# A change to a kernel

A Trainium2 kernel in raw Bass. Each change is traced through the code before it is run; then its result is given, and at the end why.

## The inputs

From the reference program:

~~~python
kernel_name = 'mk_decoder_postln_d1_seqx_r4_461b4e'
~~~

The reference program's inputs, by name, type and shape:

~~~text
x: float32 [8, 256, 256]
ctx_1024: float32 [8, 256, 256]
L0_attn_diff: float32 [4, 256, 256]
L0_attn_h_in_proj_w: float32 [1024, 256]
L0_attn_h_conv_w: float32 [512, 4]
L0_attn_h_conv_b: float32 [512]
L0_attn_h_x_proj_w: float32 [48, 512]
L0_attn_h_dt_proj_w: float32 [512, 16]
L0_attn_h_dt_proj_b: float32 [512]
L0_attn_h_A_log: float32 [512, 16]
L0_attn_h_D_param: float32 [512]
L0_attn_h_out_proj_w: float32 [256, 512]
L0_attn_d_in_proj_w: float32 [1024, 256]
L0_attn_d_conv_w: float32 [512, 4]
L0_attn_d_conv_b: float32 [512]
L0_attn_d_x_proj_w: float32 [48, 512]
L0_attn_d_dt_proj_w: float32 [512, 16]
L0_attn_d_dt_proj_b: float32 [512]
L0_attn_d_A_log: float32 [512, 16]
L0_attn_d_D_param: float32 [512]
L0_attn_d_out_proj_w: float32 [256, 512]
L0_xattn_Wq: float32 [256, 256]
L0_xattn_bq: float32 [256]
L0_xattn_Wk: float32 [256, 256]
L0_xattn_bk: float32 [256]
L0_xattn_Wv: float32 [256, 256]
L0_xattn_bv: float32 [256]
L0_xattn_Wo: float32 [256, 256]
L0_xattn_bo: float32 [256]
L0_xattn_W1: float32 [256, 1024]
L0_xattn_b1: float32 [1024]
L0_xattn_W2: float32 [1024, 256]
L0_xattn_b2: float32 [256]
L0_xattn_ln1_g: float32 [256]
L0_xattn_ln1_b: float32 [256]
L0_xattn_ln2_g: float32 [256]
L0_xattn_ln2_b: float32 [256]
L0_ffn_router_w: float32 [160, 256]
L0_ffn_expert_bias: float32 [160]
L0_ffn_w_gate: float32 [160, 128, 256]
L0_ffn_w_down: float32 [160, 256, 128]
L0_ffn_w_gate_shared: float32 [128, 256]
L0_ffn_w_down_shared: float32 [256, 128]
~~~

## The kernel

This version passes the check below. Parts that the changes do not touch are left out, as marked.

~~~python
import concourse.bass as bass
from concourse import mybir
from contextlib import ExitStack
import numpy as np
FP32 = mybir.dt.float32
BF16 = mybir.dt.bfloat16
I32 = mybir.dt.int32
U8 = mybir.dt.uint8
U32 = mybir.dt.uint32
ACT = mybir.ActivationFunctionType
ALU = mybir.AluOpType
AX = mybir.AxisListType
P = 128
NB, T, D = 8, 256, 256
NT = NB * T
KD = D // P
QT = T // P
DI = 512
NC = DI // P
NS = 16
R = 16
TAPS = 4
# ... lines 23 to 36 left out
NTILE = NT // P
# ... lines 38 to 57 left out
NY = 4
# ... lines 59 to 63 left out
        self.sem, self.per = sem, per
    def at(self, b, c, due=False):
        v = b * self.per + c
        return (not isinstance(v, int) or v > 0) if due else v
def decoder_kernel(nc, a, out):
    ctx = ExitStack()
    with ctx:
# ... lines 71 to 74 left out
        def sig(name, per=1):
            return Sig(ctx.enter_context(nc.semaphore(name)), per)
        acc_dram = nc.dram_tensor("acc_dram", (NT, D), FP32, kind="Internal").ap()
        bc_dram = nc.dram_tensor("bc_dram", (NB, 2, NS * T), FP32, kind="Internal").ap()
# ... lines 79 to 82 left out
        w_in = sb("w_in", [P, KD, 2 * DI])
        w_conv = sb("w_conv", [P, NC, TAPS])
        w_tap = sb("w_tap", [P, NC * TAPS, P])
# ... lines 86 to 107 left out
        ident = sb("ident", [P, P])
        earlier = sb("earlier", [P, P], BF16)
        ones = sb("ones", [P, P], BF16)
        pairs = sb("pairs", [P, NTILE * TOPK])
# ... lines 112 to 131 left out
        proj_f = sig("proj_f", 9)
# ... lines 133 to 144 left out
        inflow_d = sig("inflow_d", NTAU)
        scan_d = sig("scan_d", NTAU)
        scan_go = sig("scan_go", NTAU)
        outflow_d = sig("outflow_d", NTAU)
        sum_d = sig("sum_d", NTAU)
        y_du = sig("y_du", NC)
        y_d = sig("y_d", NC)
        q_in, c_in, res_in = sig("q_in", 16), sig("c_in", 16), sig("res_in", 16)
        v_f, v_c, kT_f, kT_c = sig("v_f"), sig("v_c"), sig("kT_f"), sig("kT_c")
        out_f, r0_d = sig("out_f"), sig("r0_d")
        x1T_f, x1T_c, qT_f, qT_c = sig("x1T_f"), sig("x1T_c"), sig("qT_f"), sig("qT_c")
        sco_f, max_d, p_d = sig("sco_f"), sig("max_d"), sig("p_d")
        pT_f, pT_c = sig("pT_f"), sig("pT_c")
        vo_f, vo_c = sig("vo_f", 2), sig("vo_c", 2)
        rsum_d, mg_f, mg_c = sig("rsum_d"), sig("mg_f"), sig("mg_c")
        x2aT_f, x2aT_c, h_f, h_c = sig("x2aT_f"), sig("x2aT_c"), sig("h_f", 4), sig("h_c", 4)
        ff_f, ff_c = sig("ff_f"), sig("ff_c")
        stat1 = [sig(f"stat1_{i}", QT) for i in range(4)]
        stat2 = [sig(f"stat2_{i}") for i in range(4)]
        root_d = [sig(f"root_d{i}", 4) for i in range(4)]
        norm_d = [sig(f"norm_d{i}") for i in range(4)]
        base_d = sig("base_d", 2)
        aff1_d = sig("aff1_d", 3)
        aff2_d = sig("aff2_d")
        res_d = sig("res_d")
        x2T_f, x2T_c = sig("x2T_f"), sig("x2T_c")
        lg_f, lg_c, lg_e, cnt_f = sig("lg_f"), sig("lg_c"), sig("lg_e"), sig("cnt_f")
        sh_f, sh_c, hs_d, so_f, acc_d = sig("sh_f"), sig("sh_c"), sig("hs_d"), sig("so_f"), sig("acc_d")
        acc_st = sig("acc_st", 16)
        pick = sig("pick", 14)
        mask_d, cum_f, cum_c, msum_d = sig("mask_d"), sig("cum_f"), sig("cum_c"), sig("msum_d")
        addr = sig("addr", 4)
        addr_d = sig("addr_d")
        ranked = sig("ranked")
        scat = sig("scat", 16 * QT * TOPK)
        settled, far_d = sig("settled"), sig("far_d")
# ... lines 181 to 187 stand in the diff
        hT = sb("hT", [P, KF, T])
        th = sb("th", [P, NC, T])
        u = [sb(f"u{i}", [P, NC, T]) for i in range(2)]
        sz = [sb(f"sz{i}", [P, NC, T]) for i in range(2)]
        dl = [sb(f"dl{i}", [P, NC, T]) for i in range(2)]
        du = [sb(f"du{i}", [P, NC, T]) for i in range(2)]
        xdb = sb("xdb", [XP, T])
        bc_all = sb("bc_all", [P, NG, 2 * SG * T])
        bc = [bc_all[:, i, :].rearrange("p (a n t) -> p a n t", a=2, n=SG) for i in range(NG)]
        inf_all = sb("inf_all", [P, NI, SG, T])
        inf = [inf_all[:, i, :, :] for i in range(NI)]
        hb_all = sb("hb_all", [P, NH, SG, T])
        hb = [hb_all[:, i, :, :] for i in range(NH)]
        x1 = [sb(f"x1_{i}", [P, QT, D]) for i in range(2)]
        aT = sb("aT", [P, KD, T])
        fT = sb("fT", [P, KD, T])
        qT = sb("qT", [P, KD, T])
        kT = sb("kT", [P, KD, T])
        vv = sb("vv", [P, QT, D])
        pe_ = aT
        base2 = sb("base2", [P, QT, D])
        x2a = sb("x2a", [P, QT, D])
        x2 = [x2e[i][:, :, 0:D] for i in range(2)]
        hs = sb("hs", [P, T])
        acc = sb("acc", [P, QT, D])
        stats = sb("stats", [P, 4, QT, 6])
        mv = sb("mv", [P, 4, QT, 2])
        ve = sb("ve", [P, 4, QT])
        rs = sb("rs", [P, 4, QT])
        off = sb("off", [P, 4, QT])
        nmx = sb("nmx", [P, QT])
        ssum = sb("ssum", [P, QT])
        rsum = sb("rsum", [P, QT])
        key = sb("key", [P, QT, NE])
        rep = sb("rep", [P, QT, NE])
        msk_b = sb("msk_b", [P, QT, NE], BF16)
        cum = sb("cum", [P, QT, NE])
        hth = cum[:, :, :].rearrange("p q e -> p (q e)")[:, 0:T]
        iota_i = [cum[:, q, :].bitcast(I32) for q in range(2)]
        pairs_i = key[:, 0, 0:NTILE * TOPK].bitcast(I32)
        top = sb("top", [P, QT, TOPK])
        ti = sb("ti", [P, QT, TOPK], U32)
        pr = sb("pr", [P, QT, TOPK])
        psm = sb("psm", [P, QT])
        ad_f = sb("ad_f", [P, QT, TOPK])
        ad_i = [sb(f"ad_i{i}", [P, QT, TOPK], I32) for i in range(2)]
        hth_l = sz[0][:, 0, :]
        st_l = sz[0][:, 1, 0:72].rearrange("p (n w) -> p n w", w=6)
        mv_l = sz[0][:, 1, 72:96].rearrange("p (n w) -> p n w", w=2)
        rs_l = sz[0][:, 1, 96:108]
        eps_l = sz[0][:, 1, 110:111]
        ad_7 = sz[0][:, 1, 112:128].bitcast(I32).rearrange("p (q k) -> p q k", q=QT)
        x2a_7, base2_7 = dl[0][:, 0:2, :], dl[0][:, 2:4, :]
        x2aT_6, x2aT_7, x2T_7 = du[0][:, 0:2, :], du[0][:, 2:4, :], du[0][:, 0:2, :]
# ... lines 242 to 247 stand in the diff
            return bank[:, :].rearrange("p (c t) -> p c t", c=2)
        def states(tile):
            return tile[:, :].rearrange("p (n t) -> p n t", n=SG)
        def exists(b):
            return not isinstance(b, int) or 0 <= b < NB
        FIRST_CROWDED = NEAR // T
        def crowded(b):
            return isinstance(b, int) and b >= FIRST_CROWDED
        def tile_at(s, p, t):
            if t < 0:
                return s - 1, 1 - p, t + NTAU
            if t >= NTAU:
                return s + 1, 1 - p, t - NTAU
            return s, p, t
        FIRST_TURN = -2
        L5, L6, L7 = NB - 3, NB - 2, NB - 1
        DA0 = [DA[0][:, 0:512], DA[0][:, 512:1024]]
        DA1 = [DA[1][:, 0:512], DA[1][:, 512:1024]]
        A7 = DA0
        H6 = [PB, QA]
        RAW = {L5: QF, L6: PB, L7: PB}
        HOMED = {L5: DA1[1], L6: QA, L7: QA}
        lifted = sz[0][:, 2, 0:P // 2].bitcast(BF16)
        def step(q, k):
            return QT * k + q + 1
        def step23(b, q, k):
            return step(q, k) if b == L6 else 10 * QT + 10 * q + k + 1
        def rows_half(q):
            return slice(q * P, (q + 1) * P)
        def two(ap):
            return ap.rearrange("p (c t) -> p c t", c=2)
        def front_sync(sp):
            for dst, src in ((w_in, "w_in"), (w_conv, "conv_w"), (b_conv, "conv_b"), (w_xp, "w_xp"),
                             (w_dt, "w_dt"), (b_dt, "dt_b"), (a_neg, "A_log"), (d_par, "D")):
                sp.dma_start(whole(dst), a[src]).then_inc(w_mamba.sem, 16)
            def x_load(b):
                if proj_f.at(b - 1, 6, True):
                    sp.wait_ge(proj_f.sem, proj_f.at(b - 1, 9 if b == 1 else 6))
                sp.sem_inc(tick, 1)
                sp.dma_start(xt[:, :, :], a["xT"][:, :, bass.ts(b, T)]).then_inc(xt_in.sem, 16)
            def bc_out(b):
                sp.wait_ge(xdb_c.sem, xdb_c.at(b, 1))
                sp.sem_inc(tick, 1)
                sp.dma_start(bc_dram[b].rearrange("a (n t) -> (a n) t", n=NS), xdb[2 * R:XP, :]).then_inc(bc_w.sem, 16)
            def bc_load(b, g):
                if g == 0:
                    sp.wait_ge(bc_w.sem, bc_w.at(b, 16))
                    sp.sem_inc(tick, 1)
                if outflow_d.at(b - 1, NTAU - NG + g + 1, True):
                    sp.wait_ge(outflow_d.sem, outflow_d.at(b - 1, NTAU - NG + g + 1))
                src = bc_dram[b][:, g * SG * T:(g + 1) * SG * T]
                sp.sem_inc(tick, 1)
                sp.dma_start(bc[g][:, :, :, :].rearrange("p a n t -> p a (n t)"),
                             src.unsqueeze(0).broadcast_to([P, 2, SG * T])).then_inc(bc_in[g].sem, 16)
            def q_load(b):
                if v_f.at(b - 1, 1, True):
                    sp.wait_ge(v_f.sem, v_f.at(b - 1, 1))
                sp.sem_inc(tick, 1)
                sp.dma_start(ct[:, :, :], a["cT"][:, :, bass.ts(b, T)]).then_inc(q_in.sem, 16)
            def c_load(b):
                if x2aT_f.at(b - 1, 1, True):
                    sp.wait_ge(x2aT_f.sem, x2aT_f.at(b - 1, 1))
                if aff1_d.at(b - 1, 3, True):
                    sp.wait_ge(aff1_d.sem, aff1_d.at(b - 1, 3))
                sp.sem_inc(tick, 1)
                sp.dma_start(x2a[:, :, :], a["c"][bass.ts(b, T), :].rearrange("(q p) d -> p q d", p=P)).then_inc(c_in.sem, 16)
            def residual_load(b, p):
                if res_d.at(b - 2, 1, True):
                    sp.wait_ge(res_d.sem, res_d.at(b - 2, 1))
                sp.sem_inc(tick, 1)
                sp.dma_start(x1[p][:, :, :], a["x"][bass.ts(b, T), :].rearrange("(q p) d -> p q d", p=P)).then_inc(res_in.sem, 16)
            def acc_store(b):
                sp.wait_ge(acc_d.sem, acc_d.at(b, 1))
                sp.sem_inc(tick, 1)
                sp.dma_start(acc_dram[bass.ts(b, T), :].rearrange("(q p) d -> p q d", p=P), acc[:, :, :]).then_inc(acc_st.sem, 16)
            x_load(0)
            for dst, src in ((w_out, "w_out"), (w_q, "w_q"), (w_k, "w_k"), (w_v, "w_v"), (w_o, "w_o"), (b_q, "b_q"),
                             (b_k, "b_k"), (w_1, "w_1"), (b_1, "b_1"), (w_2, "w_2"), (w_r, "w_r"),
                             (ws_g, "ws_g"), (ws_d, "ws_d")):
                sp.dma_start(whole(dst), a[src]).then_inc(w_rest.sem, 16)
            for i in range(7):
                sp.dma_start(rows[:, i, :], a[ROWS[i]].unsqueeze(0).broadcast_to([P, D])).then_inc(w_rest.sem, 16)
            sp.dma_start(b_r[:, :], a["b_r"].unsqueeze(0).broadcast_to([P, NE])).then_inc(w_rest.sem, 16)
            def turn(s, p):
                if exists(s - 1):
                    c_load(s - 1)
                if s == L7:
                    last_c_load()
                if exists(s):
                    q_load(s)
                if exists(s + 1):
                    bc_out(s + 1)
                if exists(s + 2) and s > -1:
                    x_load(s + 2)
                if exists(s):
                    residual_load(s, p)
                if exists(s + 1):
                    for g in range(NG):
                        bc_load(s + 1, g)
                if s == -1:
# ... lines 348 to 359 stand in the diff
            g = nc.gpsimd
            g.memset(ident[:, :], 0.0).then_inc(k_pool.sem, 1)
            g.memset(earlier[:, :], 1.0).then_inc(k_pool.sem, 1)
            g.memset(ones[:, :], 1.0).then_inc(k_pool.sem, 1)
            g.memset(xin[:, :, 0:TAPS - 1], 0.0).then_inc(k_pool.sem, 1)
            g.memset(m_sum[:, :], 0.0).then_inc(k_pool.sem, 1)
            g.memset(m_half[:, :], -0.5).then_inc(k_pool.sem, 1)
            g.memset(zeros[:, :], 0.0).then_inc(k_pool.sem, 1)
            g.iota(iota_i[0], pattern=[[NEAR, NE]], base=0, channel_multiplier=0).then_inc(k_pool.sem, 1)
            g.iota(iota_i[1], pattern=[[-NEAR, NE]], base=LIM - REST - NEAR, channel_multiplier=0).then_inc(k_pool.sem, 1)
            g.memset(jump[:, :], 0.0).then_inc(k_pool.sem, 1)
            g.memset(one_f[:, :], 1.0).then_inc(k_pool.sem, 1)
            g.iota(pairs_i, pattern=[[P * TOPK, NTILE], [1, TOPK]], base=0, channel_multiplier=TOPK).then_inc(k_pool.sem, 1)
            g.iota(jn_i[:, :], pattern=[[1, 3]], base=0, channel_multiplier=3).then_inc(k_pool.sem, 1)
            g.iota(row_i[:, :], pattern=[[1, 1]], base=0, channel_multiplier=1).then_inc(k_pool.sem, 1)
            pool.wait_ge(k_pool.sem, 14)
            g.affine_select(out=ident[:, :], in_=ident[:, :], compare_op=ALU.not_equal, fill=1.0, base=0,
                            pattern=[[-1, P]], channel_multiplier=1).then_inc(k_pool.sem, 1)
            g.affine_select(out=earlier[:, :], in_=earlier[:, :], compare_op=ALU.is_gt, fill=0.0, base=0,
                            pattern=[[1, P]], channel_multiplier=-1).then_inc(k_pool.sem, 1)
            def inflow(b, p, t):
                gr, c = t % NG, t // NG
                if t == 0:
                    pool.wait_ge(du_d.sem, du_d.at(b, 1))
                if c == 0:
                    pool.wait_ge(bc_in[gr].sem, bc_in[gr].at(b, 16))
                if scan_go.at(b, t - 1, True):
                    pool.wait_ge(scan_go.sem, scan_go.at(b, t - 1))
                    pool.sem_inc(tick, 1)
                if scan_d.at(b, t - NI + 1, True):
                    pool.wait_ge(scan_d.sem, scan_d.at(b, t - NI + 1))
                g.tensor_tensor(inf[(b * NTAU + t) % NI][:, :, :], bc[gr][:, 0, :, :],
                                du[p][:, c, :].unsqueeze(1).to_broadcast([P, SG, T]), ALU.mult).then_inc(inflow_d.sem, 1)
            def ln_root(b, i):
                pool.wait_ge(stat2[i].sem, stat2[i].at(b, 1))
                pool.sem_inc(tick, 1)
# ... lines 396 to 403 left out
            def base_twice(b):
                if isinstance(b, int) and b == 0:
                    pool.wait_ge(w_rest.sem, 16 * 21)
                pool.wait_ge(c_in.sem, c_in.at(b, 16))
# ... lines 408 to 429 left out
            def scatter(b, p, c):
                if c == 0:
                    pool.wait_ge(addr_d.sem, addr_d.at(b, 1))
                    pool.sem_inc(tick, 1)
                q, k = c // TOPK, c % TOPK
                g.indirect_dma_start(xe_dram, bass.IndirectOffsetOnAxis(ap=ad_i[b % 2][:, q, k:k + 1], axis=0),
                                     x2e[p][:, q, :].bitcast(I32), None).then_inc(scat.sem, 16)
            def settle(b):
                pool.wait_ge(scat.sem, scat.at(b, 16 * QT * TOPK))
                pool.sem_inc(settled.sem, 1)
            pool.sem_inc(settled.sem, 1)
# ... lines 441 to 485 left out
                    inflow(s, p, 12)
                    inflow(s, p, 13)
                if exists(s - 3):
                    scatter(s - 3, 1 - p, 3)
                if exists(s - 2):
                    ln_root(s - 2, 2)
                if exists(s - 1):
                    x1_offset(s - 1, 1 - p)
                if exists(s - 2):
                    ln2_affine(s - 2, p)
                if exists(s - 3):
                    scatter(s - 3, 1 - p, 4)
                    scatter(s - 3, 1 - p, 5)
                if exists(s - 2):
                    ln_root(s - 2, 3)
                if exists(s - 1):
                    ln_root(s - 1, 1)
                if exists(s):
                    inflow(s, p, 14)
                    inflow(s, p, 15)
                if exists(s + 1):
                    inflow(s + 1, 1 - p, 0)
                if exists(s - 3):
                    scatter(s - 3, 1 - p, 6)
                if exists(s + 1):
                    inflow(s + 1, 1 - p, 1)
                if exists(s - 1):
                    ln1_affine(s - 1)
                if exists(s - 3):
                    scatter(s - 3, 1 - p, 7)
                if s == 2:
                    pool.wait_ge(blank.sem, blank.at(4, 0))
            def last_scatter(b, c):
                if c == 0:
                    pool.wait_ge(addr_d.sem, addr_d.at(b, 1))
                    pool.sem_inc(tick, 1)
                q, k = c // TOPK, c % TOPK
# ... lines 523 to 529 stand in the diff
                pool.wait_ge(stat1[0].sem, stat1[0].at(L7, step(1, 4)))
                g.tensor_tensor(x2a_7, x2a_7, x1[1][:, :, :], ALU.add).then_inc(base_d.sem, 1)
            def last_x1_offset():
                pool.wait_ge(x1T_f.sem, x1T_f.at(L7, QT))
                pool.wait_ge(base_d.sem, base_d.at(L7, 2))
                g.tensor_tensor(x1[1][:, :, :], x1[1][:, :, :], row(BB2), ALU.add).then_inc(aff2_d.sem, 1)
            def last_base2():
                pool.wait_ge(stat1[1].sem, stat1[1].at(L7, step(1, 6)))
                g.tensor_tensor(base2_7, x2a_7, row(B2), ALU.add).then_inc(aff1_d.sem, 1)
            def tail():
                base2_(L6)
                last_twice()
                for c in range(NSOON, QT * TOPK):
                    scatter(NB - 4, 0, c)
                settle(NB - 4)
                last_base_x1()
                last_x1_offset()
                for c in range(QT * TOPK):
                    last_scatter(L5, c)
                    if c == 9:
                        last_base2()
                for c in range(QT * TOPK):
                    last_scatter(L6, c)
                for c in range(QT * TOPK):
                    last_scatter(L7, c)
            for s_ in range(FIRST_TURN, NB):
                turn(s_, s_ % 2)
            tail()
            pool.wait_ge(scat.sem, scat.at(NB - 1, 16 * QT * TOPK))
        def front_scalar(act):
            s = nc.scalar
            def x_in(b, f):
                act.wait_ge(proj_f.sem, proj_f.at(b, f + 1))
                if dl_d.at(b - 1, 1, True):
                    act.wait_ge(dl_d.sem, dl_d.at(b - 1, 1))
                if isinstance(b, int) and b == 0:
                    act.wait_ge(k_pool.sem, 16)
                s.activation(xin[:, 2 * f:2 * f + 2, TAPS - 1:], pair(PB), ACT.Copy).then_inc(proj_c.sem, 1)
            def conv_out(b, p, f):
                act.wait_ge(proj_f.sem, proj_f.at(b, f + 3))
# ... lines 570 to 575 left out
            def z_in(b, p, f):
                if f == 0 and y_d.at(b - 2, NC, True):
                    act.wait_ge(y_d.sem, y_d.at(b - 2, NC))
                act.wait_ge(proj_f.sem, proj_f.at(b, f + 5))
# ... lines 580 to 586 left out
            def x_proj(b, p):
                act.wait_ge(proj_f.sem, proj_f.at(b, 7))
                if proj_f.at(b - 1, 9, True):
                    act.wait_ge(proj_f.sem, proj_f.at(b - 1, 9))
# ... lines 591 to 593 left out
            def dt_proj(b, p, f):
# ... lines 595 to 597 left out
                act.wait_ge(proj_f.sem, proj_f.at(b, 8 + f))
# ... lines 599 to 626 left out
            def copy_out(b, filled, bank, dst, done):
                act.wait_ge(filled.sem, filled.at(b, 1))
                s.activation(dst[:, :, :], pair(bank), ACT.Copy).then_inc(done.sem, 1)
# ... lines 630 to 686 left out
            for c in range(NC):
                for k in range(TAPS):
                    ins = s.activation(w_tap[:, c * TAPS + k, :], ident[:, :], ACT.Copy, scale=w_conv[:, c, k:k + 1])
            ins.then_inc(k_tap.sem, 1)
            def first_batch():
                FB = [PB, QA]
                for f in range(2):
                    act.wait_ge(proj_f.sem, f + 1)
                    s.activation(xin[:, 2 * f:2 * f + 2, TAPS - 1:], pair(FB[f]), ACT.Copy).then_inc(proj_c.sem, 1)
                for f in range(2):
                    act.wait_ge(proj_f.sem, f + 3)
# ... lines 698 to 704 left out
                act.wait_ge(proj_f.sem, 5)
                s.activation(xdb[:, :], PB[0:XP, 0:T], ACT.Copy).then_inc(xdb_c.sem, 1)
                for f in range(2):
                    act.wait_ge(proj_f.sem, f + 6)
# ... lines 709 to 714 left out
                for f in range(2):
                    act.wait_ge(proj_f.sem, f + 8)
# ... lines 717 to 822 left out
            def last_eps():
                s.activation(eps_l, zeros[:, 0:1], ACT.Copy, bias=LN_EPS).then_inc(k_tap.sem, 1)
                s.activation(lifted, ident[:, :], ACT.Copy, scale=float(LIFT)).then_inc(k_tap.sem, 1)
# ... lines 826 to 854 left out
            def x2T6_out():
                act.wait_ge(x2T_f.sem, x2T_f.at(L6, 1))
                act.wait_ge(sh_f.sem, sh_f.at(L5, 1))
# ... lines 858 to 884 left out
            def tail():
                chosen_exp(L5)
# ... lines 887 to 890 left out
                last_shared(L5)
# ... lines 892 to 925 left out
            for s_ in range(FIRST_TURN, NB):
                turn(s_, s_ % 2)
            tail()
        def front_tensor(pe):
            mm, tr = nc.tensor.matmul, nc.tensor.transpose
            def in_proj(b, f):
# ... lines 932 to 940 left out
                for i in range(2):
                    c = 2 * f + i
                    for k in range(KD):
                        ins = mm(pair(PB)[:, i, :], w_in[:, k, c * P:(c + 1) * P], xt[:, k, :],
                                 start=k == 0, stop=k == KD - 1)
                ins.then_inc(proj_f.sem, 1)
            def conv_(b, f):
                pe.wait_ge(proj_c.sem, proj_c.at(b, f + 2))
                for i in range(2):
                    c = 2 * f + i
                    for k in range(TAPS):
                        ins = mm(pair(PB)[:, i, :], w_tap[:, c * TAPS + k, :], xin[:, c, k:k + T], start=k == 0, stop=k == TAPS - 1)
                ins.then_inc(proj_f.sem, 1)
            def x_proj(b, p):
# ... lines 955 to 958 left out
                ins.then_inc(proj_f.sem, 1)
            def dt_proj(b, f):
# ... lines 961 to 967 left out
                ins.then_inc(proj_f.sem, 1)
            def sum_(b, t):
# ... lines 970 to 974 left out
                for n in range(SG):
                    ins = mm(Y[:, 0:T], ident[:, :], hb[t % NH][:, n, :],
# ... lines 977 to 988 left out
            def turned(src, bank, filled):
                for q in range(QT):
                    for k in range(KD):
                        ins = tr(pair(bank)[:, k, q * P:(q + 1) * P], src[:, q, k * P:(k + 1) * P], ident[:, :])
# ... lines 993 to 1019 left out
            def vo_turned():
                pe.wait_ge(w_rest.sem, 16 * 21)
                for k in range(KD):
                    for c in range(KD):
                        tr(pair(QA)[:, k, c * P:(c + 1) * P], w_v[:, c, k * P:(k + 1) * P], ident[:, :])
                for k in range(KD):
                    ins = tr(QF[:, k * P:(k + 1) * P], rows[:, BV, k * P:(k + 1) * P], ident[:, :])
                ins.then_inc(vo_f.sem, 1)
            def vo():
# ... lines 1029 to 1034 left out
                mm(QF[:, 0:D], ident[:, :], rows[:, BO, :], start=False, stop=True).then_inc(vo_f.sem, 1)
            def k_(b):
                if isinstance(b, int) and b == 0:
                    pe.wait_ge(w_rest.sem, 16 * 21)
                pe.wait_ge(q_in.sem, q_in.at(b, 16))
# ... lines 1040 to 1109 left out
            def crowded_rank(b):
                raw, homed = RAW[b], HOMED[b]
                total = raw[:, QT * NE:(QT + 1) * NE]
                if b == L5:
                    pe.wait_ge(lg_c.sem, lg_c.at(L5, 1))
# ... lines 1115 to 1121 left out
                mm(homed[:, 0:NE], ident[:, :], home[:, :], start=True, stop=False)
# ... lines 1123 to 1134 left out
                for q in range(QT):
                    at = slice(q * NE, (q + 1) * NE)
                    if q > 0:
                        mm(homed[:, at], ident[:, :], home[:, :], start=True, stop=False)
# ... lines 1139 to 1144 left out
            def first_batch():
                FB = [PB, QA]
                def projected(bank, half):
                    for i in range(2):
                        c = 2 * half + i
                        for k in range(KD):
                            ins = mm(pair(bank)[:, i, :], w_in[:, k, c * P:(c + 1) * P], xt[:, k, :], start=k == 0, stop=k == KD - 1)
                    ins.then_inc(proj_f.sem, 1)
# ... lines 1153 to 1157 left out
                for f in range(2):
                    pe.wait_ge(proj_c.sem, f + 1)
                    for i in range(2):
                        c = 2 * f + i
                        for k in range(TAPS):
                            ins = mm(pair(FB[f])[:, i, :], w_tap[:, c * TAPS + k, :], xin[:, c, k:k + T], start=k == 0, stop=k == TAPS - 1)
                    ins.then_inc(proj_f.sem, 1)
# ... lines 1165 to 1168 left out
                ins.then_inc(proj_f.sem, 1)
                pe.wait_ge(xdb_c.sem, 1)
                for f in range(2):
# ... lines 1172 to 1174 left out
                    ins.then_inc(proj_f.sem, 1)
# ... lines 1176 to 1283 left out
            def turned7(q, src, filled):
                for k in range(KD):
                    ins = tr(A7[q][:, k * P:(k + 1) * P], src[:, q, k * P:(k + 1) * P], ident[:, :])
# ... lines 1287 to 1308 left out
            def x2aT7(q):
                pe.wait_ge(stat1[1].sem, stat1[1].at(L7, step(q, 6)))
                turned7(q, x2a_7, x2aT_f)
            def ffn1_7(f):
                pe.wait_ge(x2aT_c.sem, x2aT_c.at(L7, QT))
                if f < 2:
                    pe.wait_ge(cum_c.sem, cum_c.at(L5, 1))
# ... lines 1316 to 1330 left out
            def last_router(b, q):
                at = slice(q * NE, (q + 1) * NE)
                if q == 0:
                    if b == L6:
                        pe.wait_ge(cum_c.sem, cum_c.at(L5, 1))
                    else:
                        pe.wait_ge(pick.sem, pick.at(L6, 6))
                mm(QF[:, at], ident[:, :], b_r[:, :], start=True, stop=False)
# ... lines 1339 to 1347 left out
            def x2aT6():
                pe.wait_ge(aff1_d.sem, aff1_d.at(L6, 2))
                pe.wait_ge(mg_c.sem, mg_c.at(L6, 1))
                for q in range(QT):
                    for k in range(KD):
                        ins = tr(two(QA)[:, k, rows_half(q)], x2a[:, q, k * P:(k + 1) * P], ident[:, :])
# ... lines 1354 to 1371 left out
            def x2T6():
                pe.wait_ge(stat1[2].sem, stat1[2].at(L6, step23(L6, 1, 9)))
                for q in range(QT):
                    for k in range(KD):
                        ins = tr(two(QA)[:, k, rows_half(q)], x2[0][:, q, k * P:(k + 1) * P], ident[:, :])
                ins.then_inc(x2T_f.sem, 1)
            def last_shared(b, src):
                if b == L5:
# ... lines 1380 to 1392 left out
            def tail():
# ... lines 1394 to 1402 left out
                last_shared(L5, fT)
                x1T7(0)
                crowded_rank(L5)
# ... lines 1406 to 1416 left out
                last_shared_out(L5)
# ... lines 1418 to 1438 left out
            for s_ in range(FIRST_TURN, NB):
                turn(s_, s_ % 2)
            tail()
        def front_vector(dve):
# ... lines 1443 to 1449 left out
            dve.sem_inc(ranked.sem, 1)
            dve.sem_inc(msum_d.sem, 1)
# ... lines 1452 to 1464 left out
            def scan(b, t):
                dve.wait_ge(decay_d.sem, decay_d.at(b, t + 1))
                dve.wait_ge(inflow_d.sem, inflow_d.at(b, t + 1))
                dve.sem_inc(scan_go.sem, 1)
# ... lines 1469 to 1489 left out
            def moments(i, src, b):
# ... lines 1491 to 1493 left out
                dve.sem_inc(tick, 1)
# ... lines 1495 to 1537 left out
            def shared_out(b, p):
                dve.wait_ge(so_f.sem, so_f.at(b, 1))
                if acc_st.at(b - 1, 16, True):
                    dve.wait_ge(acc_st.sem, acc_st.at(b - 1, 16))
                dve.wait_ge(norm_d[3].sem, norm_d[3].at(b, 1))
                v.tensor_tensor(acc[:, :, :], pair(QA), x2[p], ALU.add).then_inc(acc_d.sem, 1)
            def choose(b, lg):
                dve.wait_ge(lg_c.sem, lg_c.at(b, 1))
                dve.sem_inc(tick, 1)
                for q in range(QT):
                    v.max(top[:, q, :], lg[:, q, :]).then_inc(pick.sem, 1)
                for q in range(QT):
                    dve.wait_ge(pick.sem, pick.at(b, q + 1))
                    dve.sem_inc(tick, 1)
# ... lines 1552 to 1554 left out
            def weigh(b, rows_, lg):
# ... lines 1556 to 1564 left out
                v.tensor_copy(rows_[:, :, P0:], pairs[:, bass.ds(b * w8, w8)].rearrange("p (q k) -> p q k", q=QT)).then_inc(pick.sem, 1)
# ... lines 1566 to 1578 left out
            def address(b):
# ... lines 1580 to 1583 left out
                dve.sem_inc(ranked.sem, 1)
# ... lines 1585 to 1592 left out
            def crowded_address(b):
                raw, homed = RAW[b], HOMED[b]
                total = raw[:, QT * NE:(QT + 1) * NE]
                n = b - L5
                if b == L5:
# ... lines 1598 to 1624 left out
                if b < L7:
                    dve.wait_ge(addr.sem, addr.at(L5, 3 * n + 1))
                    v.tensor_tensor(m_sum[:, :], m_sum[:, :], msk_b[:, 1, :], ALU.add).then_inc(msum_d.sem, 1)
                dve.wait_ge(addr.sem, addr.at(L5, 3 * n + (3 if b < L7 else 2)))
# ... lines 1629 to 1731 left out
            def ln1_last():
# ... lines 1733 to 1737 left out
                for q in range(QT):
                    dve.wait_ge(st.sem, st.at(L7, step(q, 0)))
                    dve.wait_ge(mg_f.sem, mg_f.at(L7, q + 1))
                    v.scalar_tensor_tensor(x2a_7[:, q, :], A7[q][:, 0:D], rsum[:, q:q + 1], x2a_7[:, q, :],
                                           ALU.mult, ALU.add).then_inc(st.sem, 1)
                for q in range(QT):
                    dve.wait_ge(st.sem, st.at(L7, step(q, 1)))
                    v.bn_stats(st_l[:, QT + q, :], x2a_7[:, q, :]).then_inc(st.sem, 1)
# ... lines 1746 to 1748 left out
                for q in range(QT):
                    dve.wait_ge(st.sem, st.at(L7, step(q, 3)))
                    v.scalar_tensor_tensor(x2a_7[:, q, :], x2a_7[:, q, :], mv_l[:, QT + q, 0:1], rows[:, G1, :],
# ... lines 1752 to 1755 left out
                for q in range(QT):
                    dve.wait_ge(st.sem, st.at(L7, step(q, 5)))
                    v.scalar_tensor_tensor(x2a_7[:, q, :], x2a_7[:, q, :], rs_l[:, QT + q:QT + q + 1], rows[:, B1, :],
# ... lines 1759 to 1808 left out
            def last_shared_out(b):
                dve.wait_ge(so_f.sem, so_f.at(b, 1))
                dve.wait_ge(acc_st.sem, acc_st.at(b - 1, 16))
                if b == L5:
                    dve.wait_ge(norm_d[3].sem, norm_d[3].at(b, 1))
                v.tensor_tensor(acc[:, :, :], pair(Y), rows_of[b][:, :, 0:D], ALU.add).then_inc(acc_d.sem, 1)
            def tail():
                logits = QF[:, 0:QT * NE].rearrange("p (q e) -> p q e", q=QT)
                router(L5)
                choose(L5, key)
                y(L7, 1, 3)
                weigh(L5, rows_of[L5], key)
                ln0_last()
                last_shared(L5)
                softmax_last(0)
                softmax_last(1)
                crowded_address(L5)
                ln1_last()
                ln23_last(L6, (0, 1))
                last_shared_out(L5)
# ... lines 1829 to 1840 left out
            for s_ in range(FIRST_TURN, NB):
# ... lines 1842 to 1853 left out
        inf_flat = inf_all[:, :, :, :].rearrange("p i n t -> p (i n t)")
# ... lines 1855 to 1882 left out
        xg_all = inf_flat[:, 0:UNROLL * XW].rearrange("p (s c) -> p s c", c=XW)
# ... lines 1884 to 1912 left out
        def experts_sync(sp):
            last = last_filled(sp)
            sp.dma_start(way_dram.rearrange("(p c) f -> p c f", p=BJ), way[:, :, :]).then_inc(tab_w.sem, 16)
            sp.dma_start(blk_dram.rearrange("f (p c) -> p f c", p=BJ), blk_i[:, :, :]).then_inc(tab_w.sem, 16)
            sp.wait_ge(tab_w.sem, 32)
            sp.dma_start(tabs[:, :], way_dram.rearrange("j f -> (j f)").unsqueeze(0)).then_inc(tabs_in.sem, 16)
            sp.dma_start(tab[:, :], blk_dram.rearrange("f j -> (f j)").unsqueeze(0).broadcast_to([P, 3 * NBLK])).then_inc(tab_in.sem, 16)
            sp.wait_ge(tabs_in.sem, 16)
            rows_at = xe_dram.rearrange("r c -> (r c)").bitcast(U8)
            experts_at = a["w_moe"].rearrange("r c -> (r c)").bitcast(U8)
            def ways(i, h):
                _, got = nc.values_load_multi_w_load_instructions(
                    tabs[0:1, bass.ds((i * UNROLL + h * QUAD) * 2, QUAD * 2)], engines=[mybir.EngineType.SP],
                    min_val=0, max_val=(ROWS_X - P) * X_BYTES,
                    skip_runtime_bounds_check_because="the table holds byte offsets of blocks' rows and of experts' weights")
                return [(nc.s_assert_within(got[2 * q], 0, (ROWS_X - P) * X_BYTES,
                                            skip_runtime_bounds_check_because="the table holds rows where a block fits"),
                         nc.s_assert_within(got[2 * q + 1], 0, (NE - 1) * W_BYTES,
                                            skip_runtime_bounds_check_because="the copy is left out from NE on")) for q in range(QUAD)]
            def tokens(i, s_, r):
                if gt_d.at(i - 1, s_ // PAIR + 1, True):
                    sp.wait_ge(gt_d.sem, gt_d.at(i - 1, s_ // PAIR + 1))
                sp.dma_start(xg_i[s_].bitcast(U8), rows_at[bass.ds(r, P * X_BYTES)].rearrange("(p c) -> p c", p=P)).then_inc(xg_in[s_].sem, 16)
            def weights(i, s_, w):
                if dn_f.at(i - 1, s_ + 1, True):
                    sp.wait_ge(dn_f.sem, dn_f.at(i - 1, s_ + 1))
                sp.dma_start(wt[s_].bitcast(U8), experts_at[bass.ds(w, W_BYTES)].rearrange("(p c) -> p c", p=P),
                             bounds_check="skip_entire_dma").then_inc(wt_in[s_].sem, 16)
            def body(i):
                for h in range(UNROLL // QUAD):
                    got = ways(i, h)
                    for q in range(QUAD):
                        tokens(i, h * QUAD + q, got[q][0])
                        weights(i, h * QUAD + q, got[q][1])
            for h in range(UNROLL // QUAD):
                for q, (r, w) in enumerate(ways(0, h)):
                    weights(0, h * QUAD + q, w)
            sp.wait_ge(scat.sem, scat.at(NB - 1, 16 * QT * TOPK))
# ... lines 1951 to 1956 stand in the diff
            g = nc.gpsimd
            last = last_filled(pool)
            def scatter(i, s_, half):
                pool.wait_ge(pid_d.sem, pid_d.at(i, s_ // PAIR + 1))
                pool.wait_ge(dn_c.sem, dn_c.at(i, s_ + 1))
                pool.sem_inc(tick, 1)
                g.indirect_dma_start(yp_dram, bass.IndirectOffsetOnAxis(ap=pid[:, half * UNROLL + s_:half * UNROLL + s_ + 1], axis=0), ys[s_][:, :], None,
                                     bounds_check=NT * TOPK - 1, oob_is_err=False).then_inc(y_sc[s_].sem, 16)
            def body(i):
                for s_ in range(UNROLL):
                    scatter(i, s_, i % 2)
            body(0)
            further_turns(pool, last, body)
        def experts_tensor(pe):
            mm = nc.tensor.matmul
            last = last_filled(pe)
            def turned(i, s_):
                pe.wait_ge(xg_in[s_].sem, xg_in[s_].at(i, 16))
                if xgT_c.at(i, s_ - 1, True):
                    pe.wait_ge(xgT_c.sem, xgT_c.at(i, s_ - 1))
                for k in range(KD):
                    ins = nc.tensor.transpose(XT[s_ % 2][:, k * P:(k + 1) * P], xg[s_][:, k * P:(k + 1) * P], ident[:, :])
                ins.then_inc(xgT_f.sem, 1)
            def up(i, s_):
                pe.wait_ge(xgT_c.sem, xgT_c.at(i, s_ + 1))
                pe.wait_ge(wt_in[s_].sem, wt_in[s_].at(i, 16))
                if up_c.at(i, s_ - 1, True):
                    pe.wait_ge(up_c.sem, up_c.at(i, s_ - 1))
                for k in range(KD):
                    ins = mm(UP[s_ % 2][:, 0:P], wt[s_][:, k * INTER:(k + 1) * INTER], xgT[s_ % 2][:, k, :], start=k == 0, stop=k == KD - 1)
                ins.then_inc(up_f.sem, 1)
            def down(i, s_):
                pe.wait_ge(up_c.sem, up_c.at(i, s_ + 1))
                if dn_c.at(i, s_ - 1, True):
                    pe.wait_ge(dn_c.sem, dn_c.at(i, s_ - 1))
                mm(DN[s_ % 2][:, 0:D], h1[s_ % 2][:, :], wt[s_][:, KD * INTER:], start=True, stop=True).then_inc(dn_f.sem, 1)
# ... lines 1993 to 2031 left out
        def experts_vector(dve):
# ... lines 2033 to 2038 left out
            dve.wait_ge(cnt_f.sem, NB - L5)
# ... lines 2040 to 2088 left out
            link(v.scalar_tensor_tensor(blk_w[:, :], blk_w[:, :], float(NE), blk_e[:, :], ALU.mult, ALU.add))
            v.tensor_copy(blk_i[:, 0, :], blk_e[:, :])
            link(v.tensor_scalar(way[:, :, 1], blk_w[:, :], float(W_BYTES), None, ALU.mult))
            assert steps[0] == TAB_DONE and UNROLL == 1 << 3 and P == 1 << 7
            last = last_filled(dve)
            dve.wait_ge(tab_in.sem, 16)
            v.tensor_copy(tab_e[:, :], tab[:, 0:NBLK]).then_inc(tab_d.sem, 1)
            v.tensor_scalar(far[:, :], tab[:, NBLK:2 * NBLK], row_f[:, 0:1], float(FAR), ALU.is_gt, ALU.mult).then_inc(tab_d.sem, 1)
            v.tensor_scalar(beyond[:, :], tab[:, 2 * NBLK:], row_f[:, 0:1], float(FAR), ALU.is_le, ALU.mult).then_inc(tab_d.sem, 1)
            dve.wait_ge(tab_d.sem, 3)
            v.tensor_tensor(far[:, :], far[:, :], beyond[:, :], ALU.add).then_inc(tab_d.sem, 1)
            dve.wait_ge(tab_d.sem, 4)
            def turned(i, s_):
                dve.wait_ge(xgT_f.sem, xgT_f.at(i, s_ + 1))
                if up_f.at(i, s_ - 1, True):
                    dve.wait_ge(up_f.sem, up_f.at(i, s_ - 1))
                v.tensor_copy(xgT[s_ % 2][:, :, :], XT[s_ % 2][:, 0:KD * P].rearrange("p (k t) -> p k t", k=KD)).then_inc(xgT_c.sem, 1)
            def look_up(i, h, half):
                lo, hi = h * PAIR, (h + 1) * PAIR
                at = bass.ds(i * UNROLL + lo, PAIR)
                for s_ in range(lo, hi):
                    dve.wait_ge(xg_in[s_].sem, xg_in[s_].at(i, 16))
                if dn_c.at(i - 1, hi, True):
                    dve.wait_ge(dn_c.sem, dn_c.at(i - 1, hi))
                v.tensor_tensor(same[:, lo:hi, :], xg_f[:, lo:hi, E0:E0 + TOPK],
                                tab_e[:, at].unsqueeze(2).to_broadcast([P, PAIR, TOPK]), ALU.is_equal).then_inc(look_d.sem, 1)
                dve.wait_ge(look_d.sem, look_d.at(i, 2 * h + 1))
                v.tensor_tensor(part[:, lo:hi, :, :], xg_f[:, lo:hi, G0:].rearrange("p s (a k) -> p s a k", a=2),
                                same[:, lo:hi, :].unsqueeze(2).to_broadcast([P, PAIR, 2, TOPK]), ALU.mult).then_inc(look_d.sem, 1)
                dve.wait_ge(look_d.sem, look_d.at(i, 2 * h + 2))
                v.tensor_reduce(both[:, lo:hi, :], part[:, lo:hi, :, :], AX.X, ALU.add).then_inc(gt_d.sem, 1)
                dve.wait_ge(gt_d.sem, gt_d.at(i, h + 1))
                v.tensor_tensor(pid[:, half * UNROLL + lo:half * UNROLL + hi], both[:, lo:hi, 1], far[:, at], ALU.add).then_inc(pid_d.sem, 1)
            def body(i):
                for s_ in range(UNROLL):
                    turned(i, s_)
                    if s_ % PAIR == PAIR - 1:
# ... lines 2126 to 2144 stand in the diff
            def load(t):
                i = t % NY
# ... lines 2147 to 2153 stand in the diff
                if t + NY < NTILE:
                    load(t + NY)
                sp.wait_ge(fin_d.sem, fin_d.at(t, 1))
                sp.dma_start(out[t * P:(t + 1) * P, :], ot[t % 2][:, :]).then_inc(out_st[t % 2].sem, 16)
# ... lines 2158 to 2173 stand in the diff
                if t >= 2:
                    act.wait_ge(rstd_d.sem, rstd_d.at(t - 2, 1))
                nc.scalar.activation(sd[t % 2][:, :], vr[t % 2][:, :], ACT.Sqrt).then_inc(std_d.sem, 1)
        def combine_vector(dve):
# ... lines 2178 to 2184 stand in the diff
                dve.wait_ge(sum_f.sem, sum_f.at(t, 1))
                if t >= 2:
                    dve.wait_ge(std_d.sem, std_d.at(t - 2, 1))
                v.bn_stats(bs[q][:, :], S[t % len(S)][:, 0:D]).then_inc(mom.sem, 1)
                dve.wait_ge(mom.sem, mom.at(t, 1))
                v.bn_aggr(bm[q][:, :], bs[q][:, :]).then_inc(mom.sem, 1)
                dve.wait_ge(mom.sem, mom.at(t, 2))
                v.tensor_scalar(vr[q][:, :], bm[q][:, 1:2], LN_EPS, None, ALU.add).then_inc(var_d.sem, 1)
            def final(t):
                q = t % 2
                dve.wait_ge(std_d.sem, std_d.at(t, 1))
                v.reciprocal(rd[q][:, :], sd[q][:, :]).then_inc(rstd_d.sem, 1)
                dve.wait_ge(rstd_d.sem, rstd_d.at(t, 1))
                if t >= 2:
                    dve.wait_ge(out_st[q].sem, out_st[q].at(t // 2 - 1, 16))
                v.tensor_scalar(ot[q][:, :], S[t % len(S)][:, 0:D], bm[q][:, 0:1], rd[q][:, 0:1], ALU.subtract, ALU.mult).then_inc(fin_d.sem, 1)
            for t in range(NTILE + 2):
                if t < NTILE:
                    fold(t)
                if 1 <= t <= NTILE:
                    moments(t - 1)
                if t >= 2:
                    final(t - 2)
        block = ctx.enter_context(nc.Block())
        @block.sync
        def _(sp):
            front_sync(sp)
            combine_sync(sp, experts_sync(sp))
        @block.gpsimd
        def _(pool):
            front_gpsimd(pool)
            experts_gpsimd(pool)
        @block.scalar
        def _(act):
            front_scalar(act)
            experts_scalar(act)
# ... lines 2221 to 2234 left out
def kernel(**inputs):
# ... lines 2236 to 2247 left out
    arrays = {
        "x": xs, "xT": chunked(xs.T), "c": cs, "cT": chunked(cs.T),
        "w_in": chunked(m["in_proj_w"].T), "conv_w": chunked(m["conv_w"]), "conv_b": chunked(m["conv_b"]),
# ... lines 2251 to 2264 left out
    return r.results[0]["out"].reshape(NB, T, D)
~~~

## The check

Each version is built for the chip and then run in the instruction-level simulator with its race detector on. The run must end, and the outputs must be finite and agree with the reference within bounds. A version can fail by a data race, a semaphore race, a deadlock, NaN or inf, wrong values, a read of memory that it has not written, or a refusal by the build. The simulator fills memory that was never written with NaN and refuses most reads of bytes that still belong to an earlier tile.

## Change 1, to the kernel above

~~~diff
--- before.py
+++ after.py
@@ -181,7 +181,7 @@
         a_exp, k_conv = sig("a_exp"), sig("k_conv")
         blank = sig("blank", 16)
         tick = sig("tick").sem
-        c7_in = sig("c7_in", 16)
+        sums_in = sig("sums_in", 16)
         xt = sb("xt", [P, KD, T])
         ct = sb("ct", [P, KD, T])
         xin = sb("xin", [P, NC, TAPS - 1 + T])
@@ -242,6 +242,8 @@
         x2e_7 = th[:, :, :].rearrange("p c t -> p (c t)")[:, 0:QT * XW].rearrange("p (q w) -> p q w", q=QT)
         rows_of = {NB - 3: x2e[1], NB - 2: x2e[0], NB - 1: x2e_7}
         ad_of = {NB - 3: ad_i[1], NB - 2: ad_i[0], NB - 1: ad_7}
+        sums = [w_in[:, :, :].rearrange("p k c -> p (k c)"), w_tap[:, :, :].rearrange("p k c -> p (k c)")]
+        sums_of = [sums[t // 8][:, t % 8 * D:(t % 8 + 1) * D] for t in range(NTILE)]
         fresh, grown = xt[:, 0, 0:NE], xt[:, 1, 0:NE]
         full, used = xin[:, 0, 0:NE], xin[:, 1, 0:1]
         def pair(bank):
@@ -348,12 +350,21 @@
                     x_load(1)
                 if exists(s - 2):
                     acc_store(s - 2)
+            def sums_load(t0, t1):
+                at = t0 % 8 * D
+                sp.dma_start(sums[t0 // 8][:, at:at + (t1 - t0) * D].rearrange("p (t d) -> p t d", d=D),
+                             acc_dram[t0 * P:t1 * P, :].rearrange("(t p) d -> p t d", p=P)).then_inc(sums_in.sem, 16)
             def last_c_load():
                 sp.wait_ge(decay_d.sem, decay_d.at(L6, NTAU))
                 sp.sem_inc(tick, 1)
-                sp.dma_start(x2a_7, a["c"][bass.ts(L7, T), :].rearrange("(q p) d -> p q d", p=P)).then_inc(c7_in.sem, 16)
+                sp.dma_start(x2a_7, a["c"][bass.ts(L7, T), :].rearrange("(q p) d -> p q d", p=P)).then_inc(c_in.sem, 16)
             for s_ in range(FIRST_TURN, NB):
                 turn(s_, s_ % 2)
+            sp.wait_ge(acc_st.sem, acc_st.at(L5, 16))
+            sp.wait_ge(proj_f.sem, proj_f.at(L7, 9))
+            sp.sem_inc(tick, 1)
+            sums_load(0, 8)
+            sums_load(8, 2 * (L5 + 1))
             acc_store(L6)
             acc_store(L7)
         def front_gpsimd(pool):
@@ -523,7 +534,7 @@
                 g.indirect_dma_start(xe_dram, bass.IndirectOffsetOnAxis(ap=ad_of[b][:, q, k:k + 1], axis=0),
                                      rows_of[b][:, q, :].bitcast(I32), None).then_inc(scat.sem, 16)
             def last_twice():
-                pool.wait_ge(c7_in.sem, 16)
+                pool.wait_ge(c_in.sem, c_in.at(L7, 16))
                 g.tensor_tensor(x2a_7, x2a_7, x2a_7, ALU.add).then_inc(base_d.sem, 1)
             def last_base_x1():
                 pool.wait_ge(base_d.sem, base_d.at(L7, 1))
@@ -1951,6 +1962,11 @@
             for h in range(UNROLL // QUAD):
                 for q, (r, w) in enumerate(ways(0, h)):
                     tokens(0, h * QUAD + q, r)
+            sp.wait_ge(acc_st.sem, acc_st.at(L7, 16))
+            sp.sem_inc(tick, 1)
+            at = 2 * L6 % 8 * D
+            sp.dma_start(sums[1][:, at:at + 2 * QT * D].rearrange("p (t d) -> p t d", d=D),
+                         acc_dram[2 * L6 * P:, :].rearrange("(t p) d -> p t d", p=P)).then_inc(sums_in.sem, 16)
             further_turns(sp, last, body)
             return last
         def experts_gpsimd(pool):
@@ -2126,19 +2142,17 @@
                         look_up(i, s_ // PAIR, i % 2)
             body(0)
             further_turns(dve, last, body)
-        y_in = [sig(f"y_in{i}", 32) for i in range(NY)]
+        y_in = [sig(f"y_in{i}", 16) for i in range(NY)]
         out_st = [sig(f"out_st{i}", 16) for i in range(2)]
         fold_d, sum_f = sig("fold_d"), sig("sum_f")
         mom = sig("mom", 2)
         var_d, std_d, rstd_d, fin_d = sig("var_d"), sig("std_d"), sig("rstd_d"), sig("fin_d")
         half = TOPK // 2 * D
         Y8 = [bc_flat[:, i * TOPK * D:(i + 1) * TOPK * D] for i in range(NY)]
-        ac = [inf_flat[:, i * D:(i + 1) * D] for i in range(NY)]
         ot = [inf_flat[:, (NY + i) * D:(NY + i + 1) * D] for i in range(2)]
         bs, bm, vr, sd, rd = [[sz_flat[1][:, n * 16 + i * 8:n * 16 + i * 8 + w] for i in range(2)] for n, w in enumerate((6, 2, 1, 1, 1))]
         S = [PB, QA, QF]
         def combine_sync(sp, last):
-            sp.wait_ge(acc_st.sem, acc_st.at(NB - 1, 16))
             for s_ in range(UNROLL):
                 sp.wait_ge(y_sc[s_].sem, y_sc[s_].at(last, 16))
                 sp.sem_inc(tick, 1)
@@ -2147,7 +2161,6 @@
                 if t >= NY:
                     sp.wait_ge(sum_f.sem, sum_f.at(t - NY, 1))
                 sp.dma_start(Y8[i][:, :], yp_dram[t * P * TOPK:(t + 1) * P * TOPK, :].rearrange("(p k) d -> p (k d)", p=P)).then_inc(y_in[i].sem, 16)
-                sp.dma_start(ac[i][:, :], acc_dram[t * P:(t + 1) * P, :]).then_inc(y_in[i].sem, 16)
             for t in range(NY):
                 load(t)
             for t in range(NTILE):
@@ -2158,16 +2171,17 @@
             for i in range(2):
                 sp.wait_ge(out_st[i].sem, out_st[i].at(NTILE // 2 - 1, 16))
         def combine_tensor(pe):
+            pe.wait_ge(sums_in.sem, sums_in.at(3, 0))
             for t in range(NTILE):
                 i = t % NY
                 pe.wait_ge(fold_d.sem, fold_d.at(t, 1))
-                pe.wait_ge(y_in[i].sem, y_in[i].at(t // NY, 32))
+                pe.wait_ge(y_in[i].sem, y_in[i].at(t // NY, 16))
                 if t >= len(S):
                     pe.wait_ge(fin_d.sem, fin_d.at(t - len(S), 1))
                 bank = S[t % len(S)]
                 for k in range(TOPK // 2):
                     nc.tensor.matmul(bank[:, 0:D], ident[:, :], Y8[i][:, k * D:(k + 1) * D], start=k == 0, stop=False)
-                nc.tensor.matmul(bank[:, 0:D], ident[:, :], ac[i][:, :], start=False, stop=True).then_inc(sum_f.sem, 1)
+                nc.tensor.matmul(bank[:, 0:D], ident[:, :], sums_of[t], start=False, stop=True).then_inc(sum_f.sem, 1)
         def combine_scalar(act):
             for t in range(NTILE):
                 act.wait_ge(var_d.sem, var_d.at(t, 1))
@@ -2178,7 +2192,7 @@
             v = nc.vector
             def fold(t):
                 i = t % NY
-                dve.wait_ge(y_in[i].sem, y_in[i].at(t // NY, 32))
+                dve.wait_ge(y_in[i].sem, y_in[i].at(t // NY, 16))
                 v.tensor_tensor(Y8[i][:, 0:half], Y8[i][:, 0:half], Y8[i][:, half:], ALU.add).then_inc(fold_d.sem, 1)
             def moments(t):
                 q = t % 2
~~~

### Trace

1. Hunks in order.
   - Signals: `c7_in` goes, `sums_in` (16 per load) comes; the semaphore count is unchanged.
   - Views: `sums` over `w_in` and `w_tap`, and `sums_of[t]`.
   - `front_sync`: `sums_load`; `last_c_load` now increments `c_in`; after the turns come two waits and two loads from `acc_dram`.
   - Pool: `last_twice` waits on `c_in.at(L7, 16)`.
   - `experts_sync`: a wait on `acc_st` and a third sums load.
   - Combine: `y_in` goes from 32 to 16; the `ac` views, the `acc_st` wait and the per-tile `ac` load go; PE waits on `sums_in` and reads `sums_of[t]`.

2. View sizes. `w_in` is [128, 2, 1024], which is 2048 columns. `w_tap` is [128, 16, 128], also 2048 columns. Eight tiles of D=256 fill each exactly. For t=0 the view is `sums[0][0:256]`, for t=7 `sums[0][1792:2048]`, for t=12 `sums[1][1024:1280]`, for t=15 `sums[1][1792:2048]`. No SBUF is added, and the matmul still takes an SBUF fp32 operand of 256 columns into one bank. Closed.

3. Load ranges. `sums_load(0, 8)` gives at=0 and 2048 columns, rows 0 to 1023. `sums_load(8, 2 * (L5 + 1))` with L5=5 is (8, 12): at=0 in `sums[1]`, 1024 columns, rows 1024 to 1535. The third load has `at = 2 * L6 % 8 * D` = 12 % 8 * 256 = 1024 and four tiles, rows 1536 to 2047. All 16 tiles are covered once, without overlap. Each 3-D pattern keeps the partition in dim 0 on the SBUF side. Closed.

4. Are the `acc_dram` rows landed before they are read? `acc_store(s - 2)` runs in turns 2 to 7, so batches 0 to 5. `acc_st.at(L5, 16)` is 5*16+16=96, six stores. `acc_store(L6)` is issued only after that wait, so no later store can fill 96. The third load waits for `acc_st.at(L7, 16)`=128, all eight stores. Every row is written before it is read. Closed by those waits.

5. Can SP hang on the new waits? `acc_store(5)` already waits for `acc_d.at(5, 1)` in turn 7, and its DMA brings 96. `proj_f.at(L7, 9)` is 7*9+9=72, which PE reaches when the last batch's projections end; x loads and bc loads were all issued in earlier SP turns. `acc_store(L6)` and `acc_store(L7)` follow, and `last_shared_out(L6)` needs `acc_st.at(5, 16)`, which precedes. No cycle appears in the printed lines.

6. Are `w_in` and `w_tap` free when overwritten? Their printed readers are the `in_proj` and `conv_` matmuls, and those belong to the first increments of each batch's nine on `proj_f`. The Trainium skill's TensorE page says matmuls start and complete in program order, so 72 covers all earlier ones. `w_tap` was written by ScalarE before `k_tap` and read by PE afterwards. Whether an expert buffer also overlays these tensors lies in the left-out lines 1855 to 1912; the verdict does not rest on that.

7. Combine counts. `y_in[i]` now receives one DMA per use: t=0 gives `at(0, 16)`=16, t=4 gives 32, t=15 gives `at(3, 16)`=64, four loads on slot 3. Both `fold` and PE use 16. A reload at t >= NY waits on `sum_f` of t-NY, after both consumers. Closed.

8. `sums_in`: three DMAs of 16, and the only wait is `sums_in.at(3, 0)`=48. Since 48 is the total of everything that increments it, it does not matter which one finishes first. PE waits once before its first combine matmul and needs no refill. Closed.

9. `c_in`: what does the count look like at the end? SP's turn s issues `c_load(s - 1)`, so turns 1 to 7 issue batches 0 to 6, taking the count to 7*16=112. In turn 7, straight after `c_load(6)`, `last_c_load()` is issued and takes it to 128. `last_twice` waits for `c_in.at(L7, 16)`=7*16+16=128. That wait is the total and is sound, and it lies after `base_twice(6)` on Pool if that one runs in turn 7.

10. What of the wait for 112? `base_twice(b)` has `pool.wait_ge(c_in.sem, c_in.at(b, 16))`; for b=6 that is 112. Before the change only the seven `c_load` DMAs could bring it there. Now `last_c_load` adds another 16 on the same semaphore. The question is whether anything holds it back until Pool has passed the 112 wait, or until the DMA of `c_load(6)` has landed.

11. The only wait in `last_c_load` is `sp.wait_ge(decay_d.sem, decay_d.at(L6, NTAU))`, the last decay of batch 6. That belongs to batch 6's scan. The earlier loads differ: `c_load(b)` waits `x2aT_f.at(b - 1, 1)` and `aff1_d.at(b - 1, 3)`, which are reached from data that `base_twice(b - 1)` prepared, so the previous wait has been passed. For `last_c_load` the counterpart would be a signal of batch 6's post-scan work, and none is waited on. Batch 6's decays take nothing from its cross-attention residual in `x2a`.

12. Can both DMAs then be in flight? `c_load(6)` goes out once `aff1_d.at(5, 3)` is reached. The decay count for batch 6 can already be there by then, so the next DMA issues immediately, and SP waits for neither. The Trainium skill's DMA page says completion is not FIFO per issuing engine, that a semaphore counts up to 16 separate engine completions, and that two DMAs in flight sharing one semaphore let a wait pass before the earlier one has fully landed. From 96, a mix such as 10 increments of `c_load(6)` and 6 of the last load makes 112 while `x2a` is still partly stale. The `c7_in` semaphore kept these streams apart. This follows to a failure: the wait at 112 can be met by different increments.

13. Do the data themselves collide? `x2a_7` is in `dl[0][:, 0:2, :]`, `x2a` is a different tensor, and the decay wait for `dl[0]` is unchanged. So the fault is in the semaphore, with a possible unordered read of `x2a` by Pool behind it.

14. Weighing. The view arithmetic, the overwriting of the weights as far as printed, the `acc_st` thresholds and the `sums_in` and `y_in` counts hold. The sharing of `c_in` by `c_load(6)` and `last_c_load`, with only a decay wait between, leaves the wait at 112 ambiguous. It is met in turn 7, before any sums load is consumed. The remaining doubt is an ordering through left-out lines. The forecast is a semaphore race on `c_in`.

Verdict before the run: it fails with a semaphore race (chance of passing: 20 in 100).

### Result

The version failed with a semaphore race.

~~~text
SemaphoreRace: Pool (I-3960) waits for semaphore $129 c_in >= 112, which can be met by SP (I-315) (incremented it to 112) and also by SP (I-318) (incremented it to 128): on hardware the wait may pass after either.
~~~

## Trying a fix

Steps 10 and 12 found it: I-315 is `c_load(6)`, reaching 112, I-318 is `last_c_load`, reaching 128, and I-3960 is likely `base_twice(6)` on Pool. SP must wait for 112 before the last load, which keeps the shared `c_in` and needs no further semaphore.

~~~diff
--- before.py
+++ after.py
@@ -357,4 +357,5 @@
             def last_c_load():
                 sp.wait_ge(decay_d.sem, decay_d.at(L6, NTAU))
+                sp.wait_ge(c_in.sem, c_in.at(L6, 16))
                 sp.sem_inc(tick, 1)
                 sp.dma_start(x2a_7, a["c"][bass.ts(L7, T), :].rearrange("(q p) d -> p q d", p=P)).then_inc(c_in.sem, 16)
~~~

The increments from 112 to 128 now come after all those that a wait for 112 counts, so only `c_load(6)` can meet it. SP issued that load just before, and its DMA needs nothing further from SP, so the new wait adds no cycle. Counts and space are unchanged. The remaining risk is a second fault: the sums loads overwrite `w_in` and `w_tap`, and a left-out view may overlay them. That risk is moderate. Chance of passing: 80 in 100.

The patched version passed the check.

The run confirms the patched version in the simulator; it was not run on a chip. The patch cures the fault: the last load keeps `c_in`, and its increments follow those that the wait counts. "SP must wait for 112" is too strong, since a separate semaphore would also do. Given up is the overlap of `c_load(6)` with SP's later loads. That I-3960 is `base_twice(6)` is inferred: the wait in `base_twice` is printed, its calls are left out.

## Why change 1 failed

A wait for a count is safe from an increment that it did not count when that increment is ordered after the wait, or after the increments that the wait counted. The message shows that the increments of I-318 were ordered after neither. The Trainium skill's DMA page gives the reason for the rule: two DMAs in flight that share one semaphore let a wait pass before the earlier one has fully landed. Before the change `c7_in` kept the loads apart. With the shared `c_in`, Pool's wait for 112 could pass on a chip while `x2a` is still partly stale; what `base_twice` reads after it stands in left-out lines, and the version was not run on a chip.

The trace in hindsight. The forecast was right. Steps 10 to 12 decided it. Recounted, 7·16 = 112, 128 for the last load, 96 for `acc_st`, 72 for `proj_f`, 48 for `sums_in` and 64 for `y_in` all hold. Step 6's "first increments of each batch's nine" does not fit batch 0, whose fifth increment is already the x projection and for which `x_load(1)` waits for 9 instead of 6, but 72 covers those matmuls too. The placing of `base_twice(6)` in turn 7, a condition in step 9 but taken as given in step 14, and step 11's account of what `aff1_d` and `x2aT_f` follow and of what the decays read, rested on left-out lines. Step 6's question of other buffers over `w_in` and `w_tap` stayed open; the patched version keeps those sums loads and passes in the simulator, which settles it there only.

To carry over. When a DMA is moved onto a semaphore that earlier DMAs already use, check for each wait on an earlier count that the moved DMA's increments are ordered after the increments which that wait counts, or after the wait itself. A wait of the issuer for the earlier full count is one way to do so.
